# Ternary weight preparation moved onto the Vector engine, with new buffering for the FFN weight pieces and a new order of the dense-phase Vector work

A Trainium2 kernel in raw Bass, reviewed for correctness before it was run.

## The reference

~~~python
import numpy as np
import jax
import jax.numpy as jnp
def _softmax(x, axis=-1):
    return jax.nn.softmax(x, axis=axis)
def _gelu(x):
    return jax.nn.gelu(x, approximate=True)
def _silu(x):
    return jax.nn.silu(x)
def _sigmoid(x):
    return jax.nn.sigmoid(x)
def _layernorm(x, axis=-1, eps=1e-05):
    m = jnp.mean(x, axis=axis, keepdims=True)
    v = jnp.var(x, axis=axis, keepdims=True)
    return (x - m) / jnp.sqrt(v + eps)
def _scatter_add(tgt, idx, src, axis=0):
    return tgt.at[idx].add(src)
def _segment_sum(src, seg, n):
    return jax.ops.segment_sum(src, seg, n)
kernel_name = 'mk_perceiver_d1_seqx_r2_9a9650'
def setup_inputs(seed: int=0):
    np.random.seed(seed)
    _w = jnp.asarray
    def _rec_inputs():
        import jax
        import jax.numpy as jnp
        _rk = jax.random.key(seed)
        x = -0.0003929 + 0.9999 * jax.random.normal(jax.random.fold_in(_rk, 1), (16, 64, 512), jnp.float32)
        _lenS = 64 - jax.random.randint(jax.random.fold_in(_rk, 7), (16,), 0, max(1, 64 // 4) + 1, jnp.int32)
        _lenS2 = 1601 - jax.random.randint(jax.random.fold_in(_rk, 8), (16,), 0, max(1, 1601 // 4) + 1, jnp.int32)
        _ctx_768P = jax.random.normal(jax.random.fold_in(_rk, 11), (16, 16, 384), jnp.float32)
        _ctx_768c = jax.random.dirichlet(jax.random.fold_in(_rk, 511), 0.3 * jnp.ones((16,), jnp.float32), (16, 1601))
        _ctx_768t = jnp.einsum('bsk,bkd->bsd', _ctx_768c, _ctx_768P)
        _ctx_768t = _ctx_768t * jax.lax.rsqrt(jnp.mean(jnp.square(_ctx_768t)) + 1e-12) * 0.953939
        ctx_768 = -7.36909e-05 + 0.999899 * (_ctx_768t + 0.3 * jax.random.normal(jax.random.fold_in(_rk, 611), (16, 1601, 384), jnp.float32))
        return (x, ctx_768)
    x, ctx_768 = _rec_inputs()
    def _L0_xattn_setup():
        import jax, jax.numpy as jnp
        import numpy as np
        EPS = 1e-05
        def layernorm(x, g, b):
            mu = jnp.mean(x, axis=-1, keepdims=True)
            var = jnp.mean(jnp.square(x - mu), axis=-1, keepdims=True)
            return (x - mu) * jax.lax.rsqrt(var + EPS) * g + b
        key = jax.random.key(seed)
        ks = jax.random.split(key, 12)
        B, L1, L2 = (8, 1024, 1024)
        D1, D2, E = (512, 384, 512)
        s1, s2, se = (D1 ** (-0.5), D2 ** (-0.5), E ** (-0.5))
        return {'modality1': jax.random.normal(ks[0], (B, L1, D1), jnp.float32), 'modality2': jax.random.normal(ks[1], (B, L2, D2), jnp.float32), 'ln1_g': jnp.ones((D1,), jnp.float32), 'ln1_b': jnp.zeros((D1,), jnp.float32), 'ln2_g': jnp.ones((D2,), jnp.float32), 'ln2_b': jnp.zeros((D2,), jnp.float32), 'Wq': jax.random.normal(ks[2], (D1, E), jnp.float32) * s1, 'bq': jax.random.normal(ks[3], (E,), jnp.float32) * 0.01, 'Wk': jax.random.normal(ks[4], (D2, E), jnp.float32) * s2, 'bk': jax.random.normal(ks[5], (E,), jnp.float32) * 0.01, 'Wv': jax.random.normal(ks[6], (D2, E), jnp.float32) * s2, 'bv': jax.random.normal(ks[7], (E,), jnp.float32) * 0.01, 'Wo': jax.random.normal(ks[8], (E, D1), jnp.float32) * se, 'bo': jax.random.normal(ks[9], (D1,), jnp.float32) * 0.01}
    _L0_xattn_all = _L0_xattn_setup()
    _L0_xattn_in = {k: v for k, v in _L0_xattn_all.items() if k in ('ln1_g', 'ln1_b', 'ln2_g', 'ln2_b', 'Wq', 'bq', 'Wk', 'bk', 'Wv', 'bv', 'Wo', 'bo')}
    del _L0_xattn_all
    def _L0_attn_setup():
        import jax, jax.numpy as jnp
        import numpy as np
        import math
        B, L, HID, H = (4, 512, 512, 16)
        DH = HID // H
        MAX_SEQ = 512
        key = jax.random.key(seed)
        ks = jax.random.split(key, 6)
        s = 0.02
        return {'x': jax.random.normal(ks[0], (B, L, HID), jnp.float32), 'Wq': jax.random.normal(ks[1], (HID, HID), jnp.float32) * s, 'bq': jnp.zeros((HID,), jnp.float32), 'Wk': jax.random.normal(ks[2], (HID, HID), jnp.float32) * s, 'bk': jnp.zeros((HID,), jnp.float32), 'Wv': jax.random.normal(ks[3], (HID, HID), jnp.float32) * s, 'bv': jnp.zeros((HID,), jnp.float32), 'Wo': jax.random.normal(ks[4], (HID, HID), jnp.float32) * s, 'bo': jnp.zeros((HID,), jnp.float32), 'rel_emb': jax.random.normal(ks[5], (2 * MAX_SEQ - 1, DH), jnp.float32) * s}
    _L0_attn_all = _L0_attn_setup()
    _L0_attn_in = {k: v for k, v in _L0_attn_all.items() if k in ('Wq', 'bq', 'Wk', 'bk', 'Wv', 'bv', 'Wo', 'bo', 'rel_emb')}
    del _L0_attn_all
    def _L0_ffn_setup():
        import jax, jax.numpy as jnp
        import numpy as np
        EMB = 512
        FF = 4 * EMB
        def _ternary(w):
            scale = jnp.maximum(jnp.mean(jnp.abs(w)), 1e-08)
            w_t = jnp.clip(jnp.round(w / scale), -1.0, 1.0)
            return w + jax.lax.stop_gradient(w_t - w)
        key = jax.random.key(seed)
        kx, k1, k2, kb1, kb2 = jax.random.split(key, 5)
        x = jax.random.normal(kx, (4, 1024, EMB), dtype=jnp.float32)
        lim1 = 1.0 / np.sqrt(EMB)
        lim2 = 1.0 / np.sqrt(FF)
        W1 = jax.random.uniform(k1, (FF, EMB), jnp.float32, -lim1, lim1)
        b1 = jax.random.uniform(kb1, (FF,), jnp.float32, -lim1, lim1)
        W2 = jax.random.uniform(k2, (EMB, FF), jnp.float32, -lim2, lim2)
        b2 = jax.random.uniform(kb2, (EMB,), jnp.float32, -lim2, lim2)
        return {'x': x, 'W1': W1, 'b1': b1, 'W2': W2, 'b2': b2}
    _L0_ffn_all = _L0_ffn_setup()
    _L0_ffn_in = {k: v for k, v in _L0_ffn_all.items() if k in ('W1', 'b1', 'W2', 'b2')}
    del _L0_ffn_all
    return {'x': x, 'ctx_768': ctx_768, 'L0_xattn_ln1_g': _L0_xattn_in['ln1_g'], 'L0_xattn_ln1_b': _L0_xattn_in['ln1_b'], 'L0_xattn_ln2_g': _L0_xattn_in['ln2_g'], 'L0_xattn_ln2_b': _L0_xattn_in['ln2_b'], 'L0_xattn_Wq': _L0_xattn_in['Wq'], 'L0_xattn_bq': _L0_xattn_in['bq'], 'L0_xattn_Wk': _L0_xattn_in['Wk'], 'L0_xattn_bk': _L0_xattn_in['bk'], 'L0_xattn_Wv': _L0_xattn_in['Wv'], 'L0_xattn_bv': _L0_xattn_in['bv'], 'L0_xattn_Wo': _L0_xattn_in['Wo'], 'L0_xattn_bo': _L0_xattn_in['bo'], 'L0_attn_Wq': _L0_attn_in['Wq'], 'L0_attn_bq': _L0_attn_in['bq'], 'L0_attn_Wk': _L0_attn_in['Wk'], 'L0_attn_bk': _L0_attn_in['bk'], 'L0_attn_Wv': _L0_attn_in['Wv'], 'L0_attn_bv': _L0_attn_in['bv'], 'L0_attn_Wo': _L0_attn_in['Wo'], 'L0_attn_bo': _L0_attn_in['bo'], 'L0_attn_rel_emb': _L0_attn_in['rel_emb'], 'L0_ffn_W1': _L0_ffn_in['W1'], 'L0_ffn_b1': _L0_ffn_in['b1'], 'L0_ffn_W2': _L0_ffn_in['W2'], 'L0_ffn_b2': _L0_ffn_in['b2']}
def reference(x, ctx_768, L0_xattn_ln1_g, L0_xattn_ln1_b, L0_xattn_ln2_g, L0_xattn_ln2_b, L0_xattn_Wq, L0_xattn_bq, L0_xattn_Wk, L0_xattn_bk, L0_xattn_Wv, L0_xattn_bv, L0_xattn_Wo, L0_xattn_bo, L0_attn_Wq, L0_attn_bq, L0_attn_Wk, L0_attn_bk, L0_attn_Wv, L0_attn_bv, L0_attn_Wo, L0_attn_bo, L0_attn_rel_emb, L0_ffn_W1, L0_ffn_b1, L0_ffn_W2, L0_ffn_b2):
    import jax
    import jax.numpy as jnp
    def _L0_xattn_ref(modality1, modality2, ln1_g, ln1_b, ln2_g, ln2_b, Wq, bq, Wk, bk, Wv, bv, Wo, bo):
        import jax, jax.numpy as jnp
        import numpy as np
        EPS = 1e-05
        def layernorm(x, g, b):
            mu = jnp.mean(x, axis=-1, keepdims=True)
            var = jnp.mean(jnp.square(x - mu), axis=-1, keepdims=True)
            return (x - mu) * jax.lax.rsqrt(var + EPS) * g + b
        E = Wq.shape[1]
        scaling = E ** (-0.5)
        x1 = layernorm(modality1, ln1_g, ln1_b)
        x2 = layernorm(modality2, ln2_g, ln2_b)
        q = x1 @ Wq + bq
        k = x2 @ Wk + bk
        v = x2 @ Wv + bv
        scores = jnp.einsum('bqe,bke->bqk', q, k) * scaling
        attn = jax.nn.softmax(scores, axis=-1)
        ctx = jnp.einsum('bqk,bke->bqe', attn, v)
        return ctx @ Wo + bo
    def _L0_attn_ref(x, Wq, bq, Wk, bk, Wv, bv, Wo, bo, rel_emb):
        import jax, jax.numpy as jnp
        import numpy as np
        import math
        B, L, HID, H = (4, 512, 512, 16)
        DH = HID // H
        MAX_SEQ = 512
        b, l, hid = x.shape
        dh = rel_emb.shape[1]
        h = hid // dh
        max_seq = (rel_emb.shape[0] + 1) // 2
        def heads(y):
            return y.reshape(b, l, h, dh).transpose(0, 2, 1, 3)
        q = heads(x @ Wq + bq)
        k = heads(x @ Wk + bk)
        v = heads(x @ Wv + bv)
        scores = jnp.einsum('bhid,bhjd->bhij', q, k) / math.sqrt(dh)
        scores = jnp.clip(scores, -100000.0, 100000.0)
        pos_idx = jnp.arange(l)[:, None] - jnp.arange(l)[None, :] + max_seq - 1
        rel_pos = rel_emb[pos_idx]
        scores = scores + jnp.einsum('bhid,ijd->bhij', q, rel_pos)
        attn = jax.nn.softmax(scores, axis=-1)
        attn = attn / (attn.sum(axis=-1, keepdims=True) + 1e-08)
        ctx = jnp.einsum('bhij,bhjd->bhid', attn, v)
        ctx = ctx.transpose(0, 2, 1, 3).reshape(b, l, hid)
        return ctx @ Wo + bo
    def _L0_ffn_ref(x, W1, b1, W2, b2):
        import jax, jax.numpy as jnp
        import numpy as np
        EMB = 512
        FF = 4 * EMB
        def _ternary(w):
            scale = jnp.maximum(jnp.mean(jnp.abs(w)), 1e-08)
            w_t = jnp.clip(jnp.round(w / scale), -1.0, 1.0)
            return w + jax.lax.stop_gradient(w_t - w)
        h = jnp.einsum('bsd,fd->bsf', x, _ternary(W1)) + b1
        h = jax.nn.gelu(h, approximate=False)
        out = jnp.einsum('bsf,df->bsd', h, _ternary(W2)) + b2
        return out
    x = x + _L0_xattn_ref(_layernorm(x, axis=-1), ctx_768, L0_xattn_ln1_g, L0_xattn_ln1_b, L0_xattn_ln2_g, L0_xattn_ln2_b, L0_xattn_Wq, L0_xattn_bq, L0_xattn_Wk, L0_xattn_bk, L0_xattn_Wv, L0_xattn_bv, L0_xattn_Wo, L0_xattn_bo)
    x = x + _L0_attn_ref(_layernorm(x, axis=-1), L0_attn_Wq, L0_attn_bq, L0_attn_Wk, L0_attn_bk, L0_attn_Wv, L0_attn_bv, L0_attn_Wo, L0_attn_bo, L0_attn_rel_emb)
    x = x + _L0_ffn_ref(_layernorm(x, axis=-1), L0_ffn_W1, L0_ffn_b1, L0_ffn_W2, L0_ffn_b2)
    return x
_drawn_inputs = setup_inputs
def setup_inputs(seed=0):
    import zlib
    import numpy as np
    out = dict(_drawn_inputs(seed))
    spreads = {'L0_xattn_ln1_g': (1.0, 0.2),
     'L0_xattn_ln1_b': (0.0, 0.621),
     'L0_xattn_ln2_g': (1.0, 0.2),
     'L0_xattn_ln2_b': (0.0, 0.1),
     'L0_attn_bq': (0.0, 0.8),
     'L0_attn_bk': (0.0, 2.0),
     'L0_attn_bv': (0.0, 0.1),
     'L0_attn_bo': (0.0, 0.1)}
    factors = {'L0_xattn_bq': 37.261,
     'L0_xattn_bk': 64.0,
     'L0_xattn_bv': 7.594,
     'L0_xattn_bo': 7.241,
     'L0_attn_Wq': 8.0,
     'L0_attn_Wk': 8.0,
     'L0_attn_rel_emb': 8.0,
     'L0_ffn_b1': 50.597,
     'L0_ffn_b2': 64.0}
    for name, (base, spread) in spreads.items():
        noise = np.random.default_rng([zlib.crc32(name.encode()), seed]).standard_normal(out[name].shape)
        drawn = base * np.exp(spread * noise) if base else spread * noise
        out[name] = jnp.asarray(drawn.astype(out[name].dtype))
    for name, factor in factors.items():
        out[name] = (out[name] * factor).astype(out[name].dtype)
    return out
~~~

## The kernel before

This version passed the check below.

Parts that the change does not touch are left out, as marked.

~~~python
from contextlib import ExitStack
import concourse.bass as bass
from concourse import mybir
F32 = mybir.dt.float32
F16 = mybir.dt.float16
BF16 = mybir.dt.bfloat16
ALU = mybir.AluOpType
ACT = mybir.ActivationFunctionType
AX = mybir.AxisListType
P = 128
def build_program(nc, A, out, dump=None):
    B, L, D = A["x"].shape
    _, S, DC = A["ctx_768"].shape
    E = A["L0_xattn_Wq"].shape[1]
    ROWS = B * L
    NT = ROWS // P
    KD, KC, KE = D // P, DC // P, E // P
    FT = S // P
    TAIL = S - FT * P
    NJ = FT + 1
    GROUPS = [range(0, 4), range(4, 9), range(9, NJ)]
    NG = len(GROUPS)
    GROUP_OF = {j: g for g, js in enumerate(GROUPS) for j in js}
    BANKT = 512 // L
    SCALE = float(E) ** -0.5
    EPS = 1e-5
    ctx = ExitStack()
    with ctx:
        def sb(name, shape, dt=F32, stack=ctx):
            return stack.enter_context(nc.sbuf_tensor(name, shape, dt))
        def sem(name):
            return ctx.enter_context(nc.semaphore(name))
        bank = [ctx.enter_context(nc.psum_tensor(f"bank{i}", [P, 512], F32)) for i in range(2)]
        scores_ps = [ctx.enter_context(nc.psum_tensor(f"scores_ps{i}", [P, 1024], F32)) for i in range(2)]
        u_ps = ctx.enter_context(nc.psum_tensor("u_ps", [P, 512], F32))
        max_ps = ctx.enter_context(nc.psum_tensor("max_ps", [P, 512], F32))
# ... lines 37 to 42 left out
        VEC = {}
# ... lines 44 to 49 left out
        NVEC = rows
# ... lines 51 to 63 left out
        AREA = 173 * 1024 + 288
# ... lines 65 to 86 left out
        DENSE_KEPT = at
# ... lines 88 to 96 left out
        F = A["L0_ffn_b1"].shape[0]
        KF = F // P
        H = D // A["L0_attn_rel_emb"].shape[1]
        DH = D // H
        HC = P // DH
        HP = H // 2
        REL = 2 * L
        MAXP = (A["L0_attn_rel_emb"].shape[0] + 1) // 2
# ... lines 105 to 111 left out
        DENSE_BIG = at
        WPIECE = 4 * F // 4
# ... lines 114 to 119 left out
        NPART = 3
        a_all, at = carve(at, [P, B, NPART * KC + 1, L], BF16)
        raw = pair([P, NJ, DC])
        y, _ = carve(at - NJ * DC * 4, [P, NT, D])
        xh, xl = [None, None], [None, None]
        for i in range(2):
            xh[i], at = carve(at, [P, NJ, DC], F16)
            xl[i], at = carve(at, [P, NJ, DC], F16)
        xT = pair([P, 2, KC, P], F16)
        st = pair([P, NJ, 6])
        mv = pair([P, NJ, 2])
# ... lines 131 to 134 left out
        pf = pair([P, NJ, L])
        ph = pair([P, NJ, L], F16)
        pl = pair([P, NJ, L], F16)
        mxa, at = carve(at, [P, L])
        mxb, at = carve(at, [P, L])
# ... lines 140 to 148 left out
        assert at <= DENSE_KEPT
        at = DENSE_BIG
        w1T, at = carve(at, [P, KD, F], F16)
        w2T, at = carve(at, [P, KF, D], F16)
        c2T, at = carve(at, [P, KC, P])
        yn, at = carve(at, [P, D])
        yT, at = carve(at, [P, KD, P])
        q2T, at = carve(at, [P, KD, P])
        kbd, at = carve(at, [P, KD, 2, HC, L])
        vbd, at = carve(at, [P, HP, 2, 2, DH])
        anti_f, _ = carve(at, [P, P])
        gs, at = carve(at, [P, H, REL])
        rsk, at = carve(at, [P, H, L])
        early_wraw = [carve(at + i * WPIECE * 4, [P, WPIECE])[0] for i in range(2)]
        ssb, at = carve(at, [P, H, L])
        psb, at = carve(at, [P, H, L])
        ptT, at = carve(at, [P, HP, P])
        ctxT, at = carve(at, [P, KD, P])
        zn, at = carve(at, [P, D])
        zh, at = carve(at, [P, KD, P], F16)
        zl, at = carve(at, [P, KD, P], F16)
        wneg, wter = [None, None], [None, None]
        for i in range(2):
            wneg[i], _ = carve(at + 8192 * i, [P, WPIECE], F16)
            wter[i], _ = carve(at + 8192 * i + 4096, [P, WPIECE], F16)
        gf, at = carve(at, [P, KF, P])
        gh, at = carve(at, [P, KF, P], F16)
        gl, at = carve(at, [P, KF, P], F16)
        xb2, at = carve(at, [P, D])
        ot, at = carve(at, [P, D])
        xc, at = carve(at, [P, D])
        zc, at = carve(at, [P, D])
        wraw = [None, None]
        for i in range(2):
            wraw[i], at = carve(at, [P, WPIECE])
        wraw += early_wraw
        def sm(a, n=1):
            return small[:, a:a + n]
        STAT1, MV1, VE1, RS1, STAT2, MV2, VE2, RS2 = 0, 6, 8, 9, 10, 16, 18, 19
        WSUM, WSCALE, WTHR, WNTHR, BMAX, FS, FINV, BEXP = 20, 28, 30, 32, 39, 40, 41, 42
        ksc = sm(48, KD)
        skew = nc.dram_tensor("skew", (P, H * REL), F32, kind="Internal").ap()
        ws, wr, ww = bank[0], bank[1], max_ps
        gbank = [scores_ps[1][:, 0:512], scores_ps[1][:, 512:1024]]
        names = """consts_ready ident_ready vec_loaded vec_T vec_ready wq_loaded wk_loaded
            ln_stat ln_aggr ln_var ln_rstd ln_done xT_ready yT_out prep_ps prep_out uc_ready a_fp32 a_part
            xvo_loaded wo_ps wo_out sel_ready raw_tail_zero bn_done aggr_done var_ready negmu_ready rstd_ready nb_ready xn_done hi_ready lo_ready
            tp_ready evac_done score_done max_a max_b max_tail max_all maxT_ready maxq_ready maxbc_ready maxbc_copied
            sub_done exp_done ph_ready pl_ready pv_done rz_ready c_ready out_stored
            dense_loaded rows_loaded abv_loaded zeros_done rel_ps rel_step ab_step wsum_done wthr_ready neg_done ter_done turned_w_ps turned_w
            small_done
            c2_ready o_ps o_taken yT_ps yT_taken q2_ps q2_taken k2_ps k2_taken v2_ps v2_taken
# ... lines 201 to 207 left out
        wsum_loaded = [sem(f"wsum_loaded{i}") for i in range(4)]
        wraw_loaded = [sem(f"wraw_loaded{i}") for i in range(4)]
        acur_loaded = [sem(f"acur_loaded{u}") for u in range(2)]
        ctx_in = A["ctx_768"]
        NAF = NPART * (KC + 1)
        tb = [scores_ps[0][:, 0:512], scores_ps[0][:, 512:1024], scores_ps[1][:, 0:512], scores_ps[1][:, 512:1024]]
        xb3 = [bank[0], bank[1], max_ps]
        OUT_WKT = KE
        OUT_WQT = OUT_WKT + KE
        OUT_S = OUT_WQT + KE
        OUT_T = OUT_S + KE
        OUT_QK = OUT_T + KD
        OUT_UC = OUT_QK + 1
        OUT_C = OUT_UC + 1
        XVO_TURNED, XVO_ROW = KE, KE + KC + 1
        WO_OUT = KE
        XVO_EARLY = KE + 2
        EXTRA = {0: ("fold", 0, tb[2], ("a_fp32", KC + 1)),
# ... lines 226 to 231 left out
        FBANK = [wr, ww, wr, ww]
        TURN_AT = [{"k": [0], "relative": [1], "values": [2, 3]},
                   {"scores": [4], "xattn_o": [5], "y_turn": [6], "q": [7], "k": [8], "relative": [9], "att_turn": [10, 11],
                    "values": [12], "att_values": [13], "att_o": [14, 15]}]
        W_BUF = [0, 1, 2, 3, 0, 1, 0, 1]
        W_BEFORE = {4: 0, 5: 1, 6: 4, 7: 5}
        NW = 8
# ... lines 239 to 248 left out
        PV_AT = {j: (2, [j + 5]) for j in range(8)}
        PV_AT |= {9: (1, [0, 1]), 10: (1, [2]), 11: (1, [3]), 12: (1, [4])}
        def back(k, u, d):
            return (k, u) if d == 0 else back(*before(k, u), d - 1)
        def at_least(eng, semaphore, value):
            if not (isinstance(value, int) and value <= 0):
                eng.wait_ge(semaphore, value)
# ... lines 256 to 274 left out
        def _(sp):
# ... lines 276 to 279 left out
            for t in range(NT):
                sp.dma_start(x_sb[:, t, :], A["x"].rearrange("b l d -> (b l) d")[t * P:(t + 1) * P, :]).then_inc(x_loaded[t // (NT // 2)], 16)
            def load_group(n, u, g):
                full = ctx_in[n, 0:FT * P, :] if isinstance(n, int) else ctx_in[bass.ds(n, 1), 0:FT * P, :].squeeze(0)
# ... lines 284 to 293 left out
            sp.dma_start(xwo, A["L0_xattn_Wo"].rearrange("(c p) e -> p c e", p=P)).then_inc(s["xvo_loaded"], 16)
            sp.wait_ge(s["xT_ready"], NT)
            for g in range(NG):
                load_group(1, 1, g)
# ... lines 298 to 302 left out
            load_a(1, 1)
            def load_next(k, u, between=None):
                for g in range(NG):
                    wait_alone(sp, s["lo_ready"], NJ * 2 * k + NJ * u + GROUPS[g][-1] + 1)
# ... lines 307 to 332 left out
            load_next(1, 1)
            sp.wait_ge(s["wsum_done"], NW)
            for dst, key in ((awq, "attn_Wq"), (awk, "attn_Wk"), (awv, "attn_Wv"), (awo, "attn_Wo")):
                sp.dma_start(dst, A["L0_" + key].rearrange("(c p) e -> p c e", p=P)).then_inc(s["dense_loaded"], 16)
# ... lines 337 to 340 left out
            def load_w(i):
                if i in W_BEFORE:
                    sp.wait_ge(s["ter_done"], W_BEFORE[i] + 1)
                src = w_piece(i)
                sp.dma_start(wraw[W_BUF[i]].rearrange("p (c e) -> p c e", c=src.shape[1]), src).then_inc(wraw_loaded[W_BUF[i]], 16)
            for i in range(4):
                load_w(i)
# ... lines 348 to 360 left out
            def store(t):
                wait_alone(sp, s["out_ready"], t + 1)
                sp.dma_start(out_rows[rows(t), :], ot).then_inc(s["stored"], 16)
            def dense(t, c1, c2, c3):
                if c1:
                    skew_store(t)
# ... lines 367 to 372 left out
            run_dense(sp, dense)
            sp.wait_ge(s["stored"], 16 * NT)
        @block.gpsimd
        def _(pool):
# ... lines 377 to 386 left out
            for i in range(4):
                sl = slice(NT // 2 * (i % 2), NT // 2 * (i % 2 + 1))
                pool.wait_ge(s["ln_var"], i + 1)
                pool.tensor_tensor(ln_r[:, sl], ln_ve[:, sl], minus_half[:, 0:NT // 2], ALU.pow).then_inc(s["ln_rstd"], 1)
            def rstd(k, u, g):
                n = 2 * k + u
# ... lines 393 to 403 left out
            def p_low(k, u):
                n = 2 * k + u
                pool.wait_ge(s["ph_ready"], n + 1)
                pool.tensor_tensor(pl[u][:, :, :], pf[u][:, :, :], ph[u][:, :, :], ALU.subtract).then_inc(s["pl_ready"], 1)
            def step(k, u, first=False, last=False):
                for j in range(NJ):
                    low_part(k, u, j)
                    if j == 0:
                        rstd(k, u, 1)
                    if j == 4:
                        rstd(k, u, 2)
                    if j == 8 and not last:
                        rstd(*after(k, u), 0)
                    if j == 10 and not first:
                        p_low(*before(k, u))
            rstd(0, 0, 0)
            step(0, 0, first=True)
            step(0, 1)
            with pool.Fori(1, B // 2 - 1) as k:
                step(k, 0)
                step(k, 1)
            step(B // 2 - 1, 0)
            step(B // 2 - 1, 1, last=True)
            p_low(B // 2 - 1, 1)
            def pw(a, b, t, var, done):
                pool.wait_ge(s[var], t + 1)
                pool.tensor_tensor(sm(b), sm(a), minus_half[:, 0:1], ALU.pow).then_inc(s[done], 1)
            pool.wait_ge(s["c_ready"], B)
            pool.affine_select(out=anti_f[:, :], in_=ones_f[:, :], compare_op=ALU.is_equal, fill=0.0, base=-(P - 1),
                               pattern=[[1, P]], channel_multiplier=1).then_inc(s["rel_step"], 1)
            pool.wait_ge(s["rel_step"], 1)
            pool.wait_ge(s["rows_loaded"], 16 * (HC + 3))
            pool.tensor_tensor(xbo, xbo, xvo_bias, ALU.add).then_inc(s["xb_ready"], 1)
            pool.wait_ge(s["xb_ready"], 1)
            def with_bias(ts):
                for t in ts:
                    pool.tensor_tensor(x_sb[:, t, :], x_sb[:, t, :], xbo, ALU.add).then_inc(s["xb_ready"], 1)
            def negative(i):
                pool.wait_ge(s["wthr_ready"], 2)
                pool.wait_ge(wraw_loaded[W_BUF[i]], 16 * (W_BUF[:i + 1].count(W_BUF[i])))
                at_least(pool, s["ter_done"], i - 1)
                pool.tensor_scalar(wneg[i % 2], wraw[W_BUF[i]], sm(WNTHR + i // 4), None, ALU.is_lt).then_inc(s["neg_done"], 1)
            with_bias([0])
            pool.memset(kbd, 0.0).then_inc(s["zeros_done"], 1)
            pool.memset(vbd, 0.0).then_inc(s["zeros_done"], 1)
            def dense(t, c1, c2, c3):
                if c1:
                    pw(VE1, RS1, t, "va1", "rs1")
                if isinstance(t, int) and t == 0:
                    for i in range(4):
                        negative(i)
                    with_bias(range(1, NT))
                if isinstance(t, int) and t == 1:
                    for i in range(4, NW):
                        negative(i)
                if c2:
                    pw(VE2, RS2, t - 1, "va2", "rs2")
                    pool.wait_ge(s["ao_taken"], t)
                    at_least(pool, s["out_ready"], t - 1)
                    pool.tensor_tensor(xb2, zc, fb2, ALU.add).then_inc(s["xb2_ready"], 1)
            run_dense(pool, dense)
        @block.scalar
        def _(act):
            act.wait_ge(s["ident_ready"], 1)
            act.copy(ident_h[:, :], ident_f[:, :]).then_inc(s["ident_ready"], 1)
            act.copy(ones_h[:, :], ones_f[:, :]).then_inc(s["ident_ready"], 1)
            act.wait_ge(s["vec_ready"], 2)
            for e in range(KE):
                act.wait_ge(s["prep_ps"], e + 1)
                act.copy(wkT[:, e, 0:DC], tb[e][:, 0:DC]).then_inc(s["prep_out"], 1)
            for e in range(KE):
                act.wait_ge(s["prep_ps"], KE + e + 1)
                act.copy(wqT[:, e, :], tb[e]).then_inc(s["prep_out"], 1)
            act.wait_ge(s["prep_ps"], 2 * KE + 2)
            for e in range(KE):
                act.activation(wkT[:, e, DC:DC + 1], u_ps[:, e:e + 1], ACT.Identity, bias=col("xattn_bk", e), scale=1.0).then_inc(s["prep_out"], 1)
            act.wait_ge(s["prep_ps"], 2 * KE + 2)
            for e in range(KE):
                act.activation(t_vec[:, e:e + 1], u_ps[:, KE + e:KE + e + 1], ACT.Identity, bias=col("xattn_bq", e), scale=1.0).then_inc(s["prep_out"], 1)
            for c in range(KD):
                act.wait_ge(s["prep_ps"], 2 * KE + 3 + c)
                act.activation(wqk[:, c, :], tb[c][:, 0:DC + 1], ACT.Identity, bias=0.0, scale=col("xattn_ln1_g", c)).then_inc(s["prep_out"], 1)
            act.wait_ge(s["prep_ps"], 2 * KE + KD + 4)
            act.copy(u_const[:, :], u_ps[:, 8:8 + KC]).then_inc(s["prep_out"], 1)
            act.copy(c_const[:, :], u_ps[:, 16:17]).then_inc(s["prep_out"], 1)
            def rows_out(h):
                for t in range(NT // 2 * h, NT // 2 * (h + 1)):
                    act.wait_ge(s["xT_ready"], t + 1)
                    act.copy(yT_all[:, :, t * P:(t + 1) * P], xb3[t % 3][:, :].rearrange("p (c r) -> p c r", c=KD)).then_inc(s["yT_out"], 1)
            def parts_out(h, part, cs=range(KC + 1)):
                HB = 512 // L
# ... lines 495 to 543 left out
            def magnitudes(i):
                act.wait_ge(wsum_loaded[i % 4], 16 * (i // 4 + 1))
                act.activation(wsum_raw[:, i % 4, :], wsum_raw[:, i % 4, :], ACT.Abs, bias=0.0, scale=1.0,
                               accum_out=sm(WSUM + i)).then_inc(s["wsum_done"], 1)
            def step(k, u, first=False, extra=None):
                for j in range(NJ):
                    norm(k, u, j)
# ... lines 551 to 624 left out
            def turned_out(t, place):
                if not isinstance(t, int) or t > 1:
                    return
                for g in TURN_AT[t].get(place, []):
                    act.wait_ge(s["turned_w_ps"], g + 1)
                    i, half = g // 2, g % 2
                    src = u_ps[:, :].bitcast(F16)
                    if i < NW // 2:
                        act.copy(w1T[:, 2 * half:2 * half + 2, 4 * i * P:4 * (i + 1) * P], src.rearrange("p (o f) -> p o f", o=2)).then_inc(s["turned_w"], 1)
                    else:
                        act.copy(w2T[:, 8 * half:8 * half + 8, (i - 4) * P:(i - 3) * P], src.rearrange("p (f o) -> p f o", f=8)).then_inc(s["turned_w"], 1)
            def dense(t, c1, c2, c3):
                turned_out(t, "scores")
                turned_out(t, "xattn_o")
# ... lines 639 to 661 left out
        def _(pe):
# ... lines 663 to 696 left out
            def turn_rows(h):
                for t in range(NT // 2 * h, NT // 2 * (h + 1)):
                    pe.wait_ge(s["ln_done"], NT + t + 1)
                    at_least(pe, s["yT_out"], t - 2)
                    for c in range(KD):
                        ins = pe.transpose(xb3[t % 3][:, c * P:(c + 1) * P], y[:, t, c * P:(c + 1) * P], ident_f[:, :])
                    ins.then_inc(s["xT_ready"], 1)
            def fold(h, m, dst):
                if m == 0:
                    pe.wait_ge(s["yT_out"], NT // 2 * (h + 1))
                    pe.wait_ge(s["prep_out"], OUT_C)
                for c in range(KD):
# ... lines 709 to 729 left out
            def extra(j):
                kind, i, dst, (readers, count) = EXTRA[j]
                pe.wait_ge(s[readers], count)
                if kind == "fold":
                    fold(1, i, dst)
# ... lines 735 to 739 left out
            turn_rows(1)
            pe.wait_ge(s["yT_out"], NT)
            for i in range(XVO_EARLY):
                at_least(pe, s["wo_out"], WO_OUT + i - 2 if i >= 2 else 0)
# ... lines 744 to 784 left out
            def products(k, u, js):
# ... lines 786 to 789 left out
                for j in js:
# ... lines 791 to 796 left out
                    for b in (ph, pl):
                        ins = pe.matmul(u_ps[:, KC * L:(KC + 1) * L], ones_h[0:m, :], b[u][0:m, j, :], start=False,
                                        stop=(j == NJ - 1 and b is pl), skip_group_check=True)
                    ins.then_inc(s["pv_done"], 1)
            def step(k, u, done=2):
                for j in range(NJ):
# ... lines 803 to 807 left out
                    if done:
                        if j == 1:
                            turn_max(*before(k, u))
                        if j == 2:
                            spread_max(*before(k, u))
                    if j in PV_AT and PV_AT[j][0] <= done:
                        products(*back(k, u, PV_AT[j][0]), PV_AT[j][1])
                    if not done and j in EXTRA:
                        extra(j)
            step(0, 0, done=0)
# ... lines 818 to 828 left out
            pe.wait_ge(s["c_ready"], B)
            pe.wait_ge(s["dense_loaded"], 16 * 4)
            def small_sums():
                pe.wait_ge(s["rel_step"], 1)
                pe.wait_ge(s["rows_loaded"], 16 * (HC + 3))
                pe.matmul(wr[:, 0:REL], rel_rows.rearrange("r h d -> r (h d)"), anti_f[:, :], start=True, stop=True).then_inc(s["rel_ps"], 1)
                pe.wait_ge(s["wsum_done"], NW)
                pe.matmul(ww[:, 0:NW], ones_f[:, :], sm(WSUM, NW), start=True, stop=True).then_inc(s["rel_ps"], 1)
                pe.wait_ge(s["ab_step"], 1)
                pe.transpose(gbank[0][0:1, 0:P], sm(BMAX), ident_f[:, :]).then_inc(s["rel_ps"], 1)
                pe.wait_ge(s["ab_step"], 2)
                pe.matmul(gbank[1][:, 0:2], ones_f[0:1, :], small[0:1, 44:46], start=True, stop=True).then_inc(s["rel_ps"], 1)
            def turn_w(t, place):
                if not isinstance(t, int) or t > 1:
                    return
                for g in TURN_AT[t].get(place, []):
                    i, half = g // 2, g % 2
                    pe.wait_ge(s["ter_done"], i + 1)
                    at_least(pe, s["turned_w"], g)
                    for b in range(8):
                        at = (b % 4) * D + (2 * half + b // 4) * P if i < NW // 2 else (8 * half + b) * P
                        ins = pe.transpose(u_ps[:, b * P // 2:(b + 1) * P // 2].bitcast(F16), wter[i % 2][:, at:at + P], ident_h[:, :])
                    ins.then_inc(s["turned_w_ps"], 1)
            def xattn_o(t):
                pe.wait_ge(s["c2_ready"], t + 1)
                at_least(pe, s["ao_taken"], t - 1)
                for c in range(KC):
                    ins = pe.matmul(ws[:, :], c2T[:, c, :], xwvo[:, c, :], start=(c == 0), stop=(c == KC - 1))
                ins.then_inc(s["o_ps"], 1)
            def att_scores(t):
                pe.wait_ge(s["k2_taken"], KD * HC * (t + 1))
                pe.wait_ge(s["q2_taken"], KD * (t + 1))
                at_least(pe, s["ctx_taken"], 4 * t)
                for c in range(KD):
                    for v in range(2):
                        ins = pe.matmul(scores_ps[0][v * L:(v + 1) * L, c * HC * L:(c + 1) * HC * L], q2T[:, c, v * L:(v + 1) * L],
                                        kbd[:, c, v, :, :].rearrange("p h j -> p (h j)"), start=True, stop=True)
                ins.then_inc(s["s_ps"], 1)
            def ffn_in(t, f4s):
                for f4 in f4s:
                    if f4 == 0:
                        pe.wait_ge(s["zT_taken"], t + 1)
                    if f4 >= 2:
                        pe.wait_ge(s["gelu_done"], KF * t + 4 * (f4 - 1))
                    for f in range(4):
                        for c in range(KD):
                            for z in (zh, zl):
                                ins = pe.matmul(FBANK[f4][:, f * P:(f + 1) * P], w1T[:, c, (4 * f4 + f) * P:(4 * f4 + f + 1) * P], z[:, c, :],
                                                start=(c == 0 and z is zh), stop=(c == KD - 1 and z is zl))
                    ins.then_inc(s["f_ps"], 1)
            def att_turn(t):
# ... lines 880 to 890 left out
            def ffn_out(t, half):
                pe.wait_ge(s["gl_ready%d" % half], t + 1)
                if half == 0:
                    at_least(pe, s["out_ready"], t)
                for f in range(KF // 2 * half, KF // 2 * (half + 1)):
                    for g in (gh, gl):
                        ins = pe.matmul(u_ps[:, :], g[:, f, :], w2T[:, f, :], start=(f == 0 and g is gh), stop=(f == KF - 1 and g is gl))
                if half == 1:
                    ins.then_inc(s["out_ps"], 1)
# ... lines 900 to 932 left out
            def z_turn(t):
# ... lines 934 to 936 left out
                ins.then_inc(s["zT_ps"], 1)
            def dense(t, c1, c2, c3):
                if c2:
                    att_scores(t - 1)
# ... lines 941 to 946 left out
                if c3:
                    z_turn(t - 2)
                    if isinstance(t, int) and t == 2:
                        pe.wait_ge(s["turned_w"], 2 * NW)
                    ffn_in(t - 2, range(3))
                if c1:
# ... lines 953 to 988 left out
        def _(dve):
# ... lines 990 to 1001 left out
            def variances(k, u, g):
                n, js = 2 * k + u, GROUPS[g]
                sl = slice(js[0], js[-1] + 1)
                dve.wait_ge(s["aggr_done"], NJ * n + js[-1] + 1)
                dve.tensor_scalar(nb[u][:, sl], mv[u][:, sl, 0], -1.0, None, ALU.mult).then_inc(s["negmu_ready"], 1)
                dve.tensor_scalar(ve[u][:, sl], mv[u][:, sl, 1], EPS, None, ALU.add).then_inc(s["var_ready"], 1)
            def early_stats():
                dve.wait_ge(s["raw_tail_zero"], 3)
# ... lines 1010 to 1014 left out
            dve.tensor_copy(vec[:, :], max_ps[:, 0:NVEC]).then_inc(s["vec_ready"], 1)
            dve.tensor_scalar(vec_s[:, :], max_ps[:, 0:NVEC], SCALE, None, ALU.mult).then_inc(s["vec_ready"], 1)
            dve.memset(mx[:, L:P], 0.0).then_inc(s["raw_tail_zero"], 1)
            for u in range(2):
                dve.memset(mv[u][:, :, :], 1.0).then_inc(s["raw_tail_zero"], 1)
            def row_stats(i, h):
                src = (x_sb, y)[i]
                half = range(NT // 2 * h, NT // 2 * (h + 1))
                for t in half:
                    if i == 0:
                        dve.wait_ge(x_loaded[h], 16 * (NT // 2))
                    else:
                        dve.wait_ge(s["ln_done"], t + 1)
                    dve.bn_stats(ln_st[:, t, :], src[:, t, :]).then_inc(s["ln_stat"], 1)
                for t in half:
                    dve.wait_ge(s["ln_stat"], NT * i + t + 1)
                    dve.bn_aggr(ln_mv[:, t, :], ln_st[:, t, :]).then_inc(s["ln_aggr"], 1)
                dve.wait_ge(s["ln_aggr"], NT * i + half[-1] + 1)
                dve.tensor_scalar(ln_ve[:, half[0]:half[-1] + 1], ln_mv[:, half[0]:half[-1] + 1, 1], EPS, None, ALU.add).then_inc(s["ln_var"], 1)
            def row_norm(i, h):
                src = (x_sb, y)[i]
# ... lines 1036 to 1056 left out
            def leave(h, part, cs=range(KC + 1)):
                HB = 512 // L
# ... lines 1059 to 1104 left out
            def context(k, u):
                n = 2 * k + u
                dve.wait_ge(s["pv_done"], NJ * (n + 1))
                dve.reciprocal(rz[:, :], u_ps[:, KC * L:(KC + 1) * L]).then_inc(s["rz_ready"], 1)
                dve.wait_ge(s["rz_ready"], n + 1)
                dve.tensor_tensor(cT[:, :, bass.ds(n * L, L)], u_ps[:, 0:KC * L].rearrange("p (c q) -> p c q", q=L),
                                  rz[:, :].unsqueeze(1).to_broadcast([P, KC, L]), ALU.mult).then_inc(s["c_ready"], 1)
            def step(k, u, done=2, last=False):
                for j in range(NJ):
# ... lines 1114 to 1122 left out
                    if done:
                        if j == 1:
                            max_of_query(*before(k, u))
                        if j == 3:
                            copy_max(*before(k, u))
                            subtract_max(*before(k, u))
                    if j == 8 and done == 2:
                        context(*back(k, u, 2))
                    if j == 9:
                        max_first(k, u)
                    if done == 0 and j - 1 in EXTRA and EXTRA[j - 1][0] == "fold":
                        weights(1, *EXTRA[j - 1][1:3])
                    if done == 1 and 1 <= j <= (NPART - 1) * (KC + 1):
                        leave(1, (j - 1) // (KC + 1) + 1, [(j - 1) % (KC + 1)])
            step(0, 0, done=0)
# ... lines 1138 to 1143 left out
            K = B // 2 - 1
# ... lines 1145 to 1155 left out
            def small_values():
                dve.wait_ge(s["rel_ps"], 3)
                dve.tensor_reduce(small[0:1, 44:45], gbank[0][0:1, 0:P], AX.X, ALU.max).then_inc(s["inv_step"], 1)
                dve.tensor_reduce(small[0:1, 45:46], gbank[0][0:1, 0:P], AX.X, ALU.max).then_inc(s["inv_step"], 1)
                dve.wait_ge(s["inv_step"], 2)
                dve.tensor_scalar(ksc[:, :], vec[:, VEC["attn_bk"][0]:VEC["attn_bk"][0] + KD], DH ** -0.5, None, ALU.mult).then_inc(s["ab_step"], 1)
                for w in range(2):
                    link2(dve.tensor_reduce(sm(WSCALE + w), ww[:, NW // 2 * w:NW // 2 * (w + 1)], AX.X, ALU.add))
                link2(dve.tensor_scalar(sm(WTHR, 2), sm(WSCALE, 2), 1.0 / (F * D), 1e-8, ALU.mult, ALU.max))
                dve.tensor_scalar(sm(WNTHR, 2), sm(WTHR, 2), -0.5, None, ALU.mult).then_inc(s["wthr_ready"], 1)
                dve.wait_ge(s["wthr_ready"], 1)
                dve.tensor_scalar(sm(WTHR, 2), sm(WTHR, 2), 0.5, None, ALU.mult).then_inc(s["wthr_ready"], 1)
                dve.wait_ge(s["rel_ps"], 4)
                INT = mybir.dt.int32
                link2(dve.tensor_scalar(sm(BEXP), gbank[1][:, 0:1], float(D), None, ALU.add))
                link2(dve.tensor_scalar(sm(BEXP).bitcast(INT), sm(BEXP).bitcast(INT), 0x7F800000, None, ALU.bitwise_and))
                link2(dve.tensor_scalar(sm(FS).bitcast(INT), sm(BEXP).bitcast(INT), -1.0, float((127 + 14 + 127) << 23), ALU.mult, ALU.add))
                link2(dve.tensor_scalar(sm(FINV).bitcast(INT), sm(BEXP).bitcast(INT), 1.0, float(-(14 << 23)), ALU.mult, ALU.add))
                link2(dve.memset(relbd, 0.0))
                for h in range(HC - 1):
                    link2(dve.tensor_copy(relbd[h * DH:(h + 1) * DH, h, :], wr[h * DH:(h + 1) * DH, 0:REL]))
                dve.tensor_copy(relbd[(HC - 1) * DH:, HC - 1, :], wr[(HC - 1) * DH:, 0:REL]).then_inc(s["small_done"], 1)
            def ternary(i):
                dve.wait_ge(s["neg_done"], i + 1)
                at_least(dve, s["turned_w_ps"], 2 * (i - 1))
                dve.scalar_tensor_tensor(out=wter[i % 2], in0=wraw[W_BUF[i]], scalar=sm(WTHR + i // 4), in1=wneg[i % 2], op0=ALU.is_gt,
                                         op1=ALU.subtract).then_inc(s["ter_done"], 1)
            dve.wait_ge(s["c_ready"], B)
            dve.wait_ge(s["pl_ready"], B)
            dve.tensor_reduce(sm(BMAX), vec[:, VEC["ffn_b1"][0]:VEC["ffn_b1"][0] + KF], AX.X, ALU.max, apply_absolute_value=True).then_inc(s["ab_step"], 1)
            def c2(t):
                at_least(dve, s["o_ps"], t)
                src = cT[:, :, t * P:(t + 1) * P] if isinstance(t, int) else cT[:, :, bass.ds(t * P, P)]
                dve.tensor_copy(c2T, src).then_inc(s["c2_ready"], 1)
            def layer_norm(t, src, dst, stat, mvc, vec_, rsc, names):
                a, b, c_, d_, e_ = names
                dve.bn_stats(sm(stat, 6), src).then_inc(s[a], 1)
                wait_alone(dve, s[a], t + 1)
                dve.bn_aggr(sm(mvc, 2), sm(stat, 6)).then_inc(s[b], 1)
                dve.wait_ge(s[b], t + 1)
                dve.tensor_scalar(sm(vec_), sm(mvc + 1), EPS, None, ALU.add).then_inc(s[c_], 1)
                dve.wait_ge(s[d_], t + 1)
                dve.tensor_scalar(dst, src, sm(mvc), sm(rsc), ALU.subtract, ALU.mult).then_inc(s[e_], 1)
            def softmax_a(t):
                dve.wait_ge(s["s_ps"], t + 1)
                at_least(dve, s["rowexp_done"], t)
                dve.tensor_scalar(ssb.rearrange("p a b -> p (a b)"), scores_ps[0][:, :], 1e5, -1e5, ALU.min, ALU.max).then_inc(s["clip_done"], 1)
                dve.wait_ge(s["clip_done"], t + 1)
# ... lines 1204 to 1209 left out
            def softmax_b(t):
# ... lines 1211 to 1217 left out
                lk(dve.tensor_tensor(rows16[:, 3, :], rows16[:, 1, :], rows16[:, 2, :], ALU.mult), 2)
                lk(dve.tensor_scalar(rows16[:, 3, :], rows16[:, 3, :], 1e-8, None, ALU.add), 3)
                lk(dve.reciprocal(rows16[:, 4, :], rows16[:, 3, :]), 4)
                lk(dve.tensor_tensor(rows16[:, 4, :], rows16[:, 4, :], rows16[:, 2, :], ALU.mult), 5)
# ... lines 1222 to 1229 left out
            def x2(t):
                dve.wait_ge(s["x1_step"], t + 1)
                dve.wait_ge(s["ao_ps"], t + 1)
                at_least(dve, s["xb2_ready"], t)
                dve.tensor_tensor(zc, tile(t), ws[:, :], ALU.add).then_inc(s["ao_taken"], 1)
                dve.wait_ge(s["ao_taken"], t + 1)
                layer_norm(t, zc, zn, STAT2, MV2, VE2, RS2, ("st2", "ag2", "va2", "rs2", "z_ready"))
            def gelu_parts(t, half):
                sl = slice(KF // 2 * half, KF // 2 * (half + 1))
                dve.wait_ge(s["gelu_done"], KF * t + KF // 2 * (half + 1))
                if half == 0:
                    at_least(dve, s["out_ps"], t)
                dve.tensor_scalar(gh[:, sl, :], gf[:, sl, :], sm(FS), None, ALU.mult).then_inc(s["gh_ready"], 1)
                dve.wait_ge(s["gh_ready"], 2 * t + half + 1)
                dve.scalar_tensor_tensor(out=gl[:, sl, :], in0=gf[:, sl, :], scalar=sm(FS), in1=gh[:, sl, :], op0=ALU.mult,
                                         op1=ALU.subtract).then_inc(s["gl_ready%d" % half], 1)
            def ctx_out(t):
# ... lines 1247 to 1256 left out
                for v in range(2):
                    for b2 in range(2):
                        r = slice(b2 * L, (b2 + 1) * L)
                        dve.tensor_tensor(vbd[v * L:(v + 1) * L, :, b2, v, :], src[r, :, v, :], bias[r, :, v, :],
                                          ALU.add).then_inc(s["v2_taken"], 1)
            def z_low(t):
                dve.wait_ge(s["zh_taken"], t + 1)
                dve.tensor_tensor(zl.rearrange("p a b -> p (a b)"), ww[:, :], zh.rearrange("p a b -> p (a b)"), ALU.subtract).then_inc(s["zT_taken"], 1)
            def result(t):
                dve.wait_ge(s["out_ps"], t + 1)
                dve.wait_ge(s["xb2_ready"], t + 1)
                at_least(dve, s["stored"], 16 * t)
                dve.scalar_tensor_tensor(out=ot, in0=u_ps[:, :], scalar=sm(FINV), in1=xb2, op0=ALU.mult, op1=ALU.add).then_inc(s["out_ready"], 1)
            def dense(t, c1, c2_, c3):
                first = t if isinstance(t, int) and t < 2 else None
                if c3:
                    z_low(t - 2)
                if c1:
                    x1(t)
                if first == 0:
                    small_values()
                if c2_:
                    softmax_a(t - 1)
                if first is not None:
                    ternary(4 * first)
                if c3:
                    gelu_parts(t - 2, 0)
                    gelu_parts(t - 2, 1)
                if c2_:
                    softmax_b(t - 1)
                if first is not None:
                    ternary(4 * first + 1)
                    ternary(4 * first + 2)
                if c2_:
                    ctx_out(t - 1)
                if first == 0:
                    dve.wait_ge(s["zeros_done"], 2)
                    dve.wait_ge(s["abv_loaded"], 16)
                    ternary(3)
                if c1:
                    v_out(t)
                if c3:
                    result(t - 2)
                if first == 1:
                    ternary(7)
                if c1 and not (isinstance(t, int) and t == NT - 1):
                    c2(t + 1)
                if c2_:
                    x2(t - 1)
            c2(0)
            run_dense(dve, dense)
def kernel(**inputs):
    import numpy as _np
    import concourse.bacc as _bacc
    from concourse import mybir as _mybir
    from concourse.bass_utils import run_bass_kernel_spmd as _run
    nc = _bacc.Bacc("TRN2", target_bir_lowering=False, num_devices=1)
    arrays, args = {}, {}
    for name, a in inputs.items():
        a = _np.ascontiguousarray(a)
        arrays[f"in_{name}_dram"] = a
        args[name] = nc.dram_tensor(f"in_{name}_dram", a.shape, _mybir.dt.from_np(a.dtype), kind="ExternalInput").ap()
    out = nc.dram_tensor("out_dram", inputs["x"].shape, _mybir.dt.float32, kind="ExternalOutput").ap()
    build_program(nc, args, out)
    return _run(nc, [arrays], core_ids=[0]).results[0]["out_dram"]
~~~

## The change

The Pool engine no longer computes the "below minus threshold" mask for the ternary FFN weights. The Vector engine now makes the mask and the ternary piece back to back in `ternary(i)`, with one `wneg` buffer and three `wter` buffers in the same 16 KiB that held two of each. The copy of the next tile's cross-attention context, `c2(t + 1)`, moves up to just after `x1(t)`, so TensorE finds it ready sooner. Pieces 2 and 3 are made after `v_out(0)`, so the first tile's critical path is not delayed by them.

~~~diff
--- before.py
+++ after.py
@@ -166,12 +166,10 @@
         ctxT, at = carve(at, [P, KD, P])
         zn, at = carve(at, [P, D])
         zh, at = carve(at, [P, KD, P], F16)
         zl, at = carve(at, [P, KD, P], F16)
-        wneg, wter = [None, None], [None, None]
-        for i in range(2):
-            wneg[i], _ = carve(at + 8192 * i, [P, WPIECE], F16)
-            wter[i], _ = carve(at + 8192 * i + 4096, [P, WPIECE], F16)
+        wneg, _ = carve(at, [P, WPIECE], F16)
+        wter = [carve(at + (i + 1) * WPIECE * 2, [P, WPIECE], F16)[0] for i in range(3)]
         gf, at = carve(at, [P, KF, P])
         gh, at = carve(at, [P, KF, P], F16)
         gl, at = carve(at, [P, KF, P], F16)
         xb2, at = carve(at, [P, D])
@@ -437,26 +435,16 @@
             pool.wait_ge(s["xb_ready"], 1)
             def with_bias(ts):
                 for t in ts:
                     pool.tensor_tensor(x_sb[:, t, :], x_sb[:, t, :], xbo, ALU.add).then_inc(s["xb_ready"], 1)
-            def negative(i):
-                pool.wait_ge(s["wthr_ready"], 2)
-                pool.wait_ge(wraw_loaded[W_BUF[i]], 16 * (W_BUF[:i + 1].count(W_BUF[i])))
-                at_least(pool, s["ter_done"], i - 1)
-                pool.tensor_scalar(wneg[i % 2], wraw[W_BUF[i]], sm(WNTHR + i // 4), None, ALU.is_lt).then_inc(s["neg_done"], 1)
             with_bias([0])
             pool.memset(kbd, 0.0).then_inc(s["zeros_done"], 1)
             pool.memset(vbd, 0.0).then_inc(s["zeros_done"], 1)
             def dense(t, c1, c2, c3):
                 if c1:
                     pw(VE1, RS1, t, "va1", "rs1")
                 if isinstance(t, int) and t == 0:
-                    for i in range(4):
-                        negative(i)
                     with_bias(range(1, NT))
-                if isinstance(t, int) and t == 1:
-                    for i in range(4, NW):
-                        negative(i)
                 if c2:
                     pw(VE2, RS2, t - 1, "va2", "rs2")
                     pool.wait_ge(s["ao_taken"], t)
                     at_least(pool, s["out_ready"], t - 1)
@@ -846,9 +834,9 @@
                     pe.wait_ge(s["ter_done"], i + 1)
                     at_least(pe, s["turned_w"], g)
                     for b in range(8):
                         at = (b % 4) * D + (2 * half + b // 4) * P if i < NW // 2 else (8 * half + b) * P
-                        ins = pe.transpose(u_ps[:, b * P // 2:(b + 1) * P // 2].bitcast(F16), wter[i % 2][:, at:at + P], ident_h[:, :])
+                        ins = pe.transpose(u_ps[:, b * P // 2:(b + 1) * P // 2].bitcast(F16), wter[i % 3][:, at:at + P], ident_h[:, :])
                     ins.then_inc(s["turned_w_ps"], 1)
             def xattn_o(t):
                 pe.wait_ge(s["c2_ready"], t + 1)
                 at_least(pe, s["ao_taken"], t - 1)
@@ -1175,11 +1163,14 @@
                 for h in range(HC - 1):
                     link2(dve.tensor_copy(relbd[h * DH:(h + 1) * DH, h, :], wr[h * DH:(h + 1) * DH, 0:REL]))
                 dve.tensor_copy(relbd[(HC - 1) * DH:, HC - 1, :], wr[(HC - 1) * DH:, 0:REL]).then_inc(s["small_done"], 1)
             def ternary(i):
+                dve.wait_ge(s["wthr_ready"], 2)
+                dve.wait_ge(wraw_loaded[W_BUF[i]], 16 * (W_BUF[:i + 1].count(W_BUF[i])))
+                dve.tensor_scalar(wneg, wraw[W_BUF[i]], sm(WNTHR + i // 4), None, ALU.is_lt).then_inc(s["neg_done"], 1)
                 dve.wait_ge(s["neg_done"], i + 1)
-                at_least(dve, s["turned_w_ps"], 2 * (i - 1))
-                dve.scalar_tensor_tensor(out=wter[i % 2], in0=wraw[W_BUF[i]], scalar=sm(WTHR + i // 4), in1=wneg[i % 2], op0=ALU.is_gt,
+                at_least(dve, s["turned_w_ps"], 2 * (i - 2))
+                dve.scalar_tensor_tensor(out=wter[i % 3], in0=wraw[W_BUF[i]], scalar=sm(WTHR + i // 4), in1=wneg, op0=ALU.is_gt,
                                          op1=ALU.subtract).then_inc(s["ter_done"], 1)
             dve.wait_ge(s["c_ready"], B)
             dve.wait_ge(s["pl_ready"], B)
             dve.tensor_reduce(sm(BMAX), vec[:, VEC["ffn_b1"][0]:VEC["ffn_b1"][0] + KF], AX.X, ALU.max, apply_absolute_value=True).then_inc(s["ab_step"], 1)
@@ -1274,8 +1265,10 @@
                 if c1:
                     x1(t)
                 if first == 0:
                     small_values()
+                if c1 and not (isinstance(t, int) and t == NT - 1):
+                    c2(t + 1)
                 if c2_:
                     softmax_a(t - 1)
                 if first is not None:
                     ternary(4 * first)
@@ -1285,23 +1278,24 @@
                 if c2_:
                     softmax_b(t - 1)
                 if first is not None:
                     ternary(4 * first + 1)
-                    ternary(4 * first + 2)
+                if first == 1:
+                    ternary(6)
                 if c2_:
                     ctx_out(t - 1)
                 if first == 0:
                     dve.wait_ge(s["zeros_done"], 2)
                     dve.wait_ge(s["abv_loaded"], 16)
-                    ternary(3)
                 if c1:
                     v_out(t)
+                if first == 0:
+                    ternary(2)
+                    ternary(3)
                 if c3:
                     result(t - 2)
                 if first == 1:
                     ternary(7)
-                if c1 and not (isinstance(t, int) and t == NT - 1):
-                    c2(t + 1)
                 if c2_:
                     x2(t - 1)
             c2(0)
             run_dense(dve, dense)
~~~

## The check

The check is the build for the chip, then a run in the instruction-level simulator with its race detector on. The run must end, and the outputs must be finite and agree with the reference within bounds. The ways it can end:

A. it passes
B. a data race: two accesses to the same memory (SBUF, PSUM or DRAM) that nothing orders, a PSUM bank conflict among them
C. a semaphore race: a wait that different increments can meet, or an increment or clear that is not ordered with a wait and can change what the wait sees
D. deadlock or hang: instructions wait on each other for ever, whether the build finds the cycle, the simulator stops, or the run times out
E. NaN or inf turns up in an output or on the way
F. wrong values: finite, but they differ from the reference by more than the check allows
G. a read of memory that was never written or still holds another tile's data, or an access out of bounds
H. the build refuses the kernel: no space, an operand or instruction that the hardware rules do not allow, or a check of the builder such as low-precision accumulation
I. the chip stops the program with an error

## The review, before the run

**Layout.** `WPIECE = 4 * F // 4` is 2048, so one F16 piece is 4096 bytes. `wneg` is at +0 and `wter[0..2]` at +4096, +8192 and +12288, ending at +16384. That matches `gf` (8192) + `gh` (4096) + `gl` (4096), so nothing spills into `xb2`.

**Aliasing with the GELU buffers.** At t == 2 TensorE runs `pe.wait_ge(s["turned_w"], 2 * NW)` before the first `ffn_in`. That value needs all 16 transposed groups, hence `ter_done` = 8, hence the last reads of `wneg` and `wter`. GELU and `gelu_parts` follow from `f_ps`. Safe.

**Earlier tenants of this area.** The Vector engine now writes two 4 KiB blocks that Pool used to write. It passes `c_ready` B, `pl_ready` B and `rel_ps` first, which cover the attention-phase users. Safe.

**`wter` reuse.** Piece i overwrites piece i-3, which needs 2(i-3+1) = 2(i-2) transposed groups. The code has `at_least(dve, s["turned_w_ps"], 2 * (i - 2))`. TensorE indexes `wter[i % 3]` as well. Safe.

**Raw weights.** `wraw_loaded` counts are unchanged. `load_w` waits for `ter_done`, which the second instruction raises only after waiting for the mask's `neg_done`. The increment therefore covers both reads of `wraw`.

**Early buffers.** `early_wraw` spans `ssb`, `psb`, `ptT`, `ctxT` and `zn`. Pieces 2 and 3 are still consumed in iteration 0, and the first `softmax_a` is in iteration 1. The group in `"scores": [4]` waits for `ter_done` 3, and group 6 at `"y_turn"` waits for 4. Both come before the later tenants write.

**Deadlock.**
- Iteration 0 asks TensorE only for groups 0–3, so `ter_done` 2. `ternary(0)` and `ternary(1)` both run before `v_out(0)`.
- `ternary(3)` needs two groups, from "k" and "relative" at t = 0.
- In iteration 1 pieces 4, 5, 6 and 7 need 4, 6, 8 and 10 groups. These stop at "values" of t = 0, then "xattn_o", "q" and "relative" of t = 1.
- In return "att_turn" needs `ter_done` 6, "values" needs 7 and "att_o" needs 8. `ternary(5)`, `(6)` and `(7)` precede `ctx_out`, `v_out` and `x2` respectively.
- Every new `turned_w_ps` threshold is lower than the old one. No cycle.

**`c2` moved.** `c2(t + 1)` waits for `o_ps` t+1, which `x1(t)` must already have because it consumes that product. The same wait protects `c2T` from TensorE's previous read. Totals of `c2_ready` are unchanged. Safe.

**Pool.** `with_bias(range(1, NT))` now simply runs earlier. `neg_done` has one producer and one waiter, both on the Vector engine, and reaches 8.

**Numerics.** The comparisons and thresholds are the same. 0/1 masks and the -1/0/1 results are exact in F16.

**Least trusted place: the single `wneg`.** `ternary(0)`'s `scalar_tensor_tensor` reads it, and `ternary(1)`'s `tensor_scalar` overwrites it with only `wthr_ready` and `wraw_loaded[1]` waited for between. Pairs 2→3 and 5→6 are adjacent too. No wait for `ter_done` i stands there.

The read after write is closed by `neg_done`. Write after write is closed because the engine has already waited for the previous `neg_done`. What remains is a write after a read on one in-order engine.

The Trainium skill's "VectorE: DVE Perf Modes" says the next op does not start until the pipe empties, and its measured stale case is a read after a write. So the data is safe. The doubt is whether the race detector demands a semaphore here: `small_values` does wait for `wthr_ready` 1 before overwriting `WTHR`, though the kernel also chains pairs that have no hazard. An `at_least(dve, s["ter_done"], i)` would remove the doubt.

Chances: A 0.60, B 0.29, C 0.01, D 0.04, E 0.01, F 0.02, G 0.01, H 0.01, I 0.01.

Forecast: A

## The result

The version failed with a data race.

~~~text
RaceCondition: Single-core race (core 0)
WRITE(area) without proper synchronization with prior op READ(area) which is DVE instruction #973, but this WRITE is only synchronized with DVE instructions through #972.
Prior Instruction I-7679 : DVE TensorScalarPtr wait:S[neg_done]>=1 out=[dt.float16@area_set+69776:[[88720, 128], [1, 2048]]] in=[dt.float32@area_set+40008:[[44360, 128], [1, 2048]], dt.float32@area_set+12966:[[44360, 128], [1, 1]], dt.float16@area_set+67728:[[88720, 128], [1, 2048]]] op0=AluOpType.is_gt reverse0=False op1=AluOpType.subtract reverse1=False apply_transpose=False is_tensor_scalar_addr=False is_scalar_tensor_tensor=True is_tensor_tensor_scan=False negate_second_output=False  update:S[ter_done]++1
Current Instruction I-7682 : DVE TensorScalarPtr wait:S[wraw_loaded1]>=16 out=[dt.float16@area_set+67728:[[88720, 128], [1, 2048]]] in=[dt.float32@area_set+42056:[[44360, 128], [1, 2048]], dt.float32@area_set+12968:[[44360, 128], [1, 1]]] op0=AluOpType.is_lt reverse0=False op1=AluOpType.bypass reverse1=False apply_transpose=False is_tensor_scalar_addr=False is_scalar_tensor_tensor=False is_tensor_tensor_scan=False negate_second_output=False  update:S[neg_done]++1
~~~

## The repair

A later version passed the same check. Against the failing version:

~~~diff
--- before.py
+++ after.py
@@ -1160,18 +1160,19 @@
                 link2(dve.tensor_scalar(sm(FS).bitcast(INT), sm(BEXP).bitcast(INT), -1.0, float((127 + 14 + 127) << 23), ALU.mult, ALU.add))
                 link2(dve.tensor_scalar(sm(FINV).bitcast(INT), sm(BEXP).bitcast(INT), 1.0, float(-(14 << 23)), ALU.mult, ALU.add))
                 link2(dve.memset(relbd, 0.0))
                 for h in range(HC - 1):
                     link2(dve.tensor_copy(relbd[h * DH:(h + 1) * DH, h, :], wr[h * DH:(h + 1) * DH, 0:REL]))
                 dve.tensor_copy(relbd[(HC - 1) * DH:, HC - 1, :], wr[(HC - 1) * DH:, 0:REL]).then_inc(s["small_done"], 1)
             def ternary(i):
                 dve.wait_ge(s["wthr_ready"], 2)
                 dve.wait_ge(wraw_loaded[W_BUF[i]], 16 * (W_BUF[:i + 1].count(W_BUF[i])))
+                at_least(dve, s["ter_done"], i)
                 dve.tensor_scalar(wneg, wraw[W_BUF[i]], sm(WNTHR + i // 4), None, ALU.is_lt).then_inc(s["neg_done"], 1)
                 dve.wait_ge(s["neg_done"], i + 1)
                 at_least(dve, s["turned_w_ps"], 2 * (i - 2))
                 dve.scalar_tensor_tensor(out=wter[i % 3], in0=wraw[W_BUF[i]], scalar=sm(WTHR + i // 4), in1=wneg, op0=ALU.is_gt,
                                          op1=ALU.subtract).then_inc(s["ter_done"], 1)
             dve.wait_ge(s["c_ready"], B)
             dve.wait_ge(s["pl_ready"], B)
             dve.tensor_reduce(sm(BMAX), vec[:, VEC["ffn_b1"][0]:VEC["ffn_b1"][0] + KF], AX.X, ALU.max, apply_absolute_value=True).then_inc(s["ab_step"], 1)
             def c2(t):
~~~

## Why

**The fault.** `ternary(i)` now runs two Vector instructions over one mask buffer. The first, `dve.tensor_scalar(wneg, wraw[W_BUF[i]], ...)`, fills `wneg`. The second, `dve.scalar_tensor_tensor(out=wter[i % 3], ..., in1=wneg, ...)`, reads it and raises `ter_done`. The next call refills `wneg`, and nothing in `ternary` makes that write wait for the previous read to complete.

**Matching the message to the code.** The prior instruction waits for `neg_done` >= 1, and `ternary(i)` waits for `neg_done` i + 1, so i = 0. Its fp16 input at 67728 is `wneg`. Its output at 69776 is 2048 fp16 elements further on, which is one `WPIECE`, so it is `wter[0]`. The current instruction is an `is_lt` with a wait on `wraw_loaded1`, that is i = 1, and it writes 67728 again.

**Why the known order stops at #972.** The last wait for a Vector result inside `ternary(0)` is the one on `neg_done`, which covers its mask. The read is #973, and the semaphore it raises on completion is `ter_done`. Taking #972 as that mask is an inference from the code order.

Before its write, `ternary(1)` waits for two things:
- `wthr_ready` 2, which was raised earlier in `small_values`.
- `wraw_loaded[1]` 16, a load that waits for no `ter_done`, because `W_BEFORE` has no entry for pieces below 4.

Neither reaches #973.

**What the change dropped.** The Pool version had `at_least(pool, s["ter_done"], i - 1)` before the mask. With two masks, piece i overwrites the mask of piece i-2, which is free at `ter_done` i-1. With one mask the distance is 1 and the value must be i. The wait was deleted with the Pool code instead of being raised by one. The wait on `turned_w_ps` guards `wter` and comes after the mask write, so it does not help.

**Other pairs.** The calls for 2 and 3, and for 5 and 6, are also adjacent. For piece 6 the load waits for `ter_done` `W_BEFORE[6] + 1` = 5, one short of the 6 needed. By the code these pairs have the same gap; the check stopped at the first one. For pairs with other work between them, a wait in that work may happen to order them; with lines left out, this is not settled here.

**The repair.** It is one line before the mask: `at_least(dve, s["ter_done"], i)`. `ter_done` is raised only by the second instruction, once per piece, so the value i means that piece i-1's read of `wneg` is complete. For i = 0 the helper emits nothing. It cannot stall for ever, since it waits for an earlier instruction on the same engine that needs nothing from the new mask.

The line supplies the missing order rather than hiding the access from the checker. The repair has no other line. The three `wter` buffers, the moved `c2(t + 1)` and the new places of pieces 2 and 3 stay as they were in a version that passes, so they have nothing to do with this failure.

**Not settled.** The failing run shows no output values, so whether the unordered write changed any number is unknown.

## On a chip

Not settled. The Trainium skill's "VectorE: DVE Perf Modes" says the drain is no data-visibility fence and that a Vector instruction that is not held can start earlier. Its measured stale cases are reads after writes, though, and nothing shown measures a write overtaking an earlier read on the same engine.

## The review in hindsight

The review named the exact pair, noted that no wait for `ter_done` i stands there, and proposed the line that the repair adds. It then chose A with 0.60 and gave B 0.29.

It named the hazard rightly: "What remains is a write after a read on one in-order engine". The unsupported step is "So the data is safe". It rested on the drain emptying the pipe before the next op. The same passage calls that drain a start-to-start gap and not a fence, and says an op that is not held starts earlier. More to the point, the check includes a race detector, and the question there was whether a wait proves the order. The review raised that question and still ranked a race below a pass.

The code held a strong sign. In `small_values`, one instruction reads `sm(WTHR, 2)` to make `sm(WNTHR, 2)`, and `dve.wait_ge(s["wthr_ready"], 1)` stands before the in-place write of `sm(WTHR, 2)`. That is the same hazard on the same engine, and it carries a wait. The review cited it and discounted it because "the kernel also chains pairs that have no hazard". Waits where there is no hazard do weaken what one wait shows, but they are no evidence that a pair with a hazard passes without one. The deleted `at_least(pool, s["ter_done"], i - 1)` was a second sign that it did not follow up.

## What to carry to other kernels

When work moves from one engine onto the engine of its consumer, list every wait deleted with it and find what each one protected. When a buffer's depth drops from two to one, its reuse wait must rise by one piece, not vanish, unless another wait or an explicit drain already orders the overwrite after the previous read. In this run the race detector did not take program order on the Vector engine as ordering a write after an earlier read: look for a wait or an explicit drain that orders the write after the read is complete.
